# A change to a kernel

A Trainium2 kernel in raw Bass. Each change is traced through the code before it is run; then its result is given, and at the end why.

## The inputs

From the reference program:

~~~python
kernel_name = 'mk_adj_preln_d2_adj_256_6cda51'
~~~

The reference program's inputs, by name, type and shape:

~~~text
x: float32 [8, 2048, 256]
adj: int32 [2048, 2048]
L0_gnn_Wq: float32 [256, 256]
L0_gnn_bq: float32 [256]
L0_gnn_Wk: float32 [256, 256]
L0_gnn_bk: float32 [256]
L0_gnn_Wv: float32 [256, 256]
L0_gnn_bv: float32 [256]
L0_gnn_Wo: float32 [256, 256]
L0_gnn_bo: float32 [256]
L0_gnn_gamma: float32 [256]
L0_gnn_beta: float32 [256]
L1_gnn_W: float32 [256, 256]
L1_gnn_a: float32 [512, 1]
~~~

## The kernel

This version passes the check below. Parts that the changes do not touch are left out, as marked.

~~~python
from contextlib import ExitStack
import concourse.bass as bass
from concourse import mybir
F32 = mybir.dt.float32
F16 = mybir.dt.float16
BF16 = mybir.dt.bfloat16
U8 = mybir.dt.uint8
I32 = mybir.dt.int32
ALU = mybir.AluOpType
ACT = mybir.ActivationFunctionType
AX_X = mybir.AxisListType.X
RMAX = bass.bass_isa.ReduceOp.max
P = 128
# ... lines 14 to 17 left out
SLOPE = 0.2
R_CAP = 100.0
CREDIT = 16
def gnn_two_layers(nc, x, adj_t, wq_t, bq, wk_t, bk, wv_t, bv, wo_t, bo, gamma, beta, w1, a1, out):
    B, N, F = x.shape
    G = 512
    T = G // P
    NG = N // G
    NB = N // P
# ... lines 27 to 29 left out
    PAIRS = HEADS // 2
    CHUNK = 256
    CH = N // CHUNK
    CB = CHUNK // P
    SLOTS = CH * PAIRS
# ... lines 35 to 37 left out
    PROJ = 6
    W1C = F + 2
    TURNS = 7
    HC = F + 1
    kq_d = nc.dram_tensor("kq_scratch", (B + 1, 4, F, N), F16, kind="Internal").ap()
    x1_d = nc.dram_tensor("x1_scratch", (B, N, F), F32, kind="Internal").ap()
    s1_d = nc.dram_tensor("s1_scratch", (B, NB, P), F32, kind="Internal").ap()
# ... lines 45 to 47 left out
    with ExitStack() as ctx:
        def sb(name, shape, dt):
            return ctx.enter_context(nc.sbuf_tensor(name, shape, dt))
        def pb(name, shape):
            return ctx.enter_context(nc.psum_tensor(name, shape, F32))
        def sem(name):
            return ctx.enter_context(nc.semaphore(name))
# ... lines 55 to 69 left out
        ks = sb("ks", [P, HEADS, N], F16)
        v = sb("v", [P, NB, F], F32)
        h2 = sb("h2", [P, NB, HC], F32)
# ... lines 73 to 79 stand in the diff
        lim_h = limits[:, :, :, :].rearrange("p i c n -> p i (c n)")
        ht = [t.rearrange("p a n -> p (a n)").bitcast(F16).rearrange("p (s n) -> p s n", s=2)
              for t in (lim_h[:, 0:1, :], nums[:, 6:8, :])]
        qs = sb("qs", [P, 2, HEADS, G], F16)
        probs = sb("probs", [P, 4, CB * G], F32)
        kq_s = [t.rearrange("p a n -> p (a n)").bitcast(F16).rearrange("p (i k n) -> p i k n", i=4, k=KB)
                for t in (lim_h[:, 1:3, :], probs[:, 0:2, :], lim_h[:, 1:3, :], nums[:, 12:16, :])]
        presum = sb("presum", [P, 4, G], F32)
        den_s = sb("den_s", [P, G], F32)
        den_r = sb("den_r", [P, HEADS * CHH * G // P], F32)
        inv_b = sb("inv_b", [P, PAIRS, CHH, G], F32)
        acc = sb("acc", [P, PAIRS, G], F32)
        ctx_t = sb("ctx_t", [P, PAIRS, G], F32)
        tg = sb("tg", [P, T, F], F32)
        xbg = sb("xbg", [P, T, F], F32)
# ... lines 95 to 101 stand in the diff
        s2m = sb("s2m", [P, NB], F32)
        b12 = sb("b12", [P, 2, NB], F32)
        hs, hs_r = (x1g[:, :, :].rearrange("p t f -> p (t f)")[:, i * HC:(i + 1) * HC] for i in range(2))
        hs3 = sb("hs3", [P, 3, HC], BF16)
# ... lines 106 to 108 left out
        rvec = probs[:, 2:4, :].rearrange("p a n -> p (a n)")
        prob1 = probs[:, 0:2, :].rearrange("p a (c n) -> p (a c) n", c=CB)
        scaled = presum
        ps_s = [pb(f"ps_s{i}", [P, CB * G]) for i in range(2)]
        ps_n = [pb(f"ps_n{i}", [P, G]) for i in range(2)]
        ps_d = pb("ps_d", [P, G])
        ps_x = pb("ps_x", [P, G])
        kq_ps = [ps_n[0][:, :], ps_n[1][:, :], ps_s[1][:, 0:G], ps_s[1][:, G:2 * G]]
# ... lines 117 to 128 left out
        var_a = sem("var_a")
        inv_a = sem("inv_a")
        stats_a = sem("stats_a")
        h_ready = sem("h_ready")
# ... lines 133 to 167 left out
        x1_out = sem("x1_out")
        var_u = sem("var_u")
        inv_u = sem("inv_u")
        stats_u = sem("stats_u")
        h1_ready = sem("h1_ready")
        h1t_hi = sem("h1t_hi")
        s1_turned = sem("s1_turned")
        s1_taken = sem("s1_taken")
        s1_out = sem("s1_out")
        s2_max = sem("s2_max")
# ... lines 178 to 184 stand in the diff
        scaled_ready = sem("scaled_ready")
        prob1_ready = sem("prob1_ready")
# ... lines 187 to 191 left out
        chain_a, chain_t, chain_u, chain_d, chain_s = (sem(f"chain_{x}") for x in "atuds")
        counted = [
            chain_a, chain_t, chain_u, chain_d, chain_s, *x_in, var_a, inv_a, stats_a, h_ready,
# ... lines 195 to 208 stand in the diff
        DIVIDE_SECOND = dict(zip(range(3, 7), (halfs_slots(1)[i:i + 2] for i in range(0, HALF, 2))))
        def hold(eng):
            eng.nop(nofuse=True)
        wst = [xg[0][:, 0:KB, :], xg[1][:, 0:KB, :]]
# ... lines 213 to 216 left out
        def _(sp):
# ... lines 218 to 238 left out
            def load_x(b, g, gi):
                if g >= 2:
                    sp.wait_ge(h_ready, gi - 1 + CREDIT)
                sp.dma_start(xg[g % 2], rows(x, b, g)).then_inc(x_in[g % 2], 16)
            def store_projected(b, g, gi):
                sp.wait_ge(kq_ready, 4 * gi + 4 + CREDIT)
                sp.dma_start(kq_d[b, :, :, bass.ds(g * G, G)].rearrange("i (k p) n -> p (i k) n", p=P),
                             kq_s[g][:, :, :, :].rearrange("p i k n -> p (i k) n")).then_inc(kq_out[min(g, 1)], 16)
# ... lines 247 to 255 left out
            def store_x1(b, g, gi):
                sp.wait_ge(x1_ready, gi + 1 + CREDIT)
                sp.dma_start(rows(x1_d, b, g), x1g[:, :, :]).then_inc(x1_out, 16)
            def spread(b, g, gi, half):
# ... lines 260 to 271 left out
                sp.wait_ge(normed, SLOTS * gi + HALF * half + CREDIT)
                hold(sp)
                sp.wait_ge(inv_out, 16 * (hg_i + 1) + CREDIT)
                for h in range(HEADS):
                    sp.dma_start(inv_b[h % 2 * DH:(h % 2 + 1) * DH, h // 2, :, :],
                                 inv_d[b, g, half, rows_h * h:rows_h * (h + 1), :]
                                 .rearrange("r n -> (r n)").rearrange("(a c n) -> a c n", a=1, c=CHH)
                                 .to_broadcast([DH, CHH, G])).then_inc(inv_in[h // 2], 16)
# ... lines 280 to 282 left out
            def finish_projection(b, n, g0):
                store_projected(b, NG - 1, g0 + NG - 1)
                sp.wait_ge(kq_out[0], 16 * n + CREDIT)
                hold(sp)
                sp.wait_ge(kq_out[1], 16 * (NG - 1) * n + CREDIT)
                hold(sp)
                for part in range(2):
                    sp.dma_start(ks[part * DH:(part + 1) * DH, :, :],
# ... lines 291 to 300 stand in the diff
                hold(sp)
                spread(b, 0, NG * b, 0)
# ... lines 303 to 311 left out
                gl = NG * b + NG - 1
                g0 = NG * b + NG
                nb = (b + 1) % B
                load_tail(b, NG - 1, gl)
                sp.wait_ge(normed, SLOTS * gl + HALF + CREDIT)
                hold(sp)
                load_x(nb, 0, g0)
                load_x(nb, 1, g0 + 1)
                spread(b, NG - 1, gl, 1)
                load_x(nb, 2, g0 + 2)
                store_projected(b + 1, 0, g0)
                load_x(nb, 3, g0 + 3)
                store_projected(b + 1, 1, g0 + 1)
                store_x1(b, NG - 1, gl)
                store_projected(b + 1, 2, g0 + 2)
                sp.wait_ge(s1_taken, b + 1 + CREDIT)
                sp.dma_start(s1_d[b, :, :], s1t[:, :]).then_inc(s1_out, 16)
# ... lines 329 to 335 stand in the diff
                    sp.wait_ge(out_ready, 4 * gi + CREDIT)
                    sp.dma_start(x1t[:, :, :], rows(x1_d, b, g)).then_inc(x1_in, 16)
                    store_out(b, g, gi)
            sp.wait_ge(out_done, 16 * NG * B + CREDIT)
        def work_views(work):
            return (work[:, 0:6 * T].rearrange("p (t s) -> p t s", t=T), work[:, 6 * T:8 * T].rearrange("p (t s) -> p t s", t=T),
                    work[:, 8 * T:9 * T], work[:, 9 * T:10 * T], work[:, 10 * T:11 * T])
        def variances(dve, src, work, done, chain, n):
            st, mv, var, _, _ = work_views(work)
            for t in range(T):
                last = nc.vector.bn_stats(st[:, t, :], src[:, t, :])
            last.then_inc(chain, 1)
            dve.wait_ge(chain, n + 1 + CREDIT)
            hold(dve)
            for t in range(T):
                last = nc.vector.bn_aggr(mv[:, t, :], st[:, t:t + 1, :])
            last.then_inc(chain, 1)
            dve.wait_ge(chain, n + 2 + CREDIT)
            nc.vector.tensor_scalar(var, mv[:, :, 1], EPS, None, ALU.add).then_inc(done, 1)
        def inverse_deviations(work, inv, done):
            var = work_views(work)[2]
            nc.gpsimd.tensor_tensor(inv, var, minus_half[:, :], ALU.pow).then_inc(done, 1)
        def shifts(work, inv, shift, done):
            mv = work_views(work)[1]
            nc.vector.scalar_tensor_tensor(out=shift, in0=mv[:, :, 0], scalar=-1.0, in1=inv,
                                           op0=ALU.mult, op1=ALU.mult).then_inc(done, 1)
        def norm_args(inv, shift, t):
            return dict(scale=inv[:, t:t + 1], bias=shift[:, t:t + 1])
        @block.gpsimd
        def _(pool):
# ... lines 366 to 370 left out
            nc.gpsimd.memset(h2[:, :, F:HC], 1.0).then_inc(pool_set, 1)
            pool.wait_ge(const_in, 16 * 9)
            pool.wait_ge(setup_done, 1)
            def deviations_a(gi, g):
# ... lines 375 to 414 stand in the diff
        @block.vector
        def _(dve):
# ... lines 417 to 426 left out
            for i in range(4):
# ... lines 428 to 444 left out
                nc.vector.tensor_tensor(dst[:, 1, :, :], src, dst[:, 0, :, :], ALU.subtract).then_inc(step, 1)
                dve.wait_ge(step, steps[0])
                dve.sem_inc(wst_used, 1)
            for c in range(NB):
# ... lines 449 to 454 left out
            dve.wait_ge(count_done, NB)
            for i in range(2):
                last = nc.vector.tensor_scalar(no_nb[:, i * CB * G:(i + 1) * CB * G], ps_s[i][:, :], 0.5, None, ALU.is_lt)
                if i == 1:
# ... lines 459 to 470 stand in the diff
            def project(gi, g, i):
                if i < 4:
                    dve.wait_ge(kq_hi, 4 * gi + i + 1 + CREDIT)
                    w, k = 1 - i // 2, i % 2
                    nc.vector.scalar_tensor_tensor(
                        out=kq_s[g][:, 2 * (i // 2) + 1, k, :], in0=kq_ps[i], scalar=bias_qk[:, w, k:k + 1],
                        in1=kq_s[g][:, 2 * (i // 2), k, :], op0=ALU.add, op1=ALU.subtract).then_inc(kq_ready, 1)
                    return
                dve.wait_ge(proj_ready, PROJ * gi + i + 1 + CREDIT)
                for t in range(2):
                    last = nc.vector.tensor_tensor(v[:, T * g + 2 * (i - 4) + t, :], ps_d[:, t * F:(t + 1) * F],
                                                   bv_b[:, :], ALU.add)
                last.then_inc(v_ready, 1)
            def bound(gi, u):
# ... lines 485 to 488 left out
                dve.wait_ge(num_ready, SLOTS * gi + u // 2 - 1 + CREDIT)
# ... lines 490 to 493 left out
            def invert(gi, half):
                dve.wait_ge(den_in, 64 * (2 * gi + half + 1) + CREDIT)
                nc.vector.reciprocal(den_r[:, :], den_r[:, :]).then_inc(inv_ready, 1)
            def divide(gi, slots):
                for s in slots:
                    c, p = s // PAIRS, s % PAIRS
                    dve.wait_ge(inv_in[p], 32 * (2 * gi + c // CHH + 1) + CREDIT)
                    dve.wait_ge(num_taken, SLOTS * gi + s + 1 + CREDIT)
# ... lines 502 to 504 left out
                for s in slots:
                    c, p = s // PAIRS, s % PAIRS
                    n = (halfs_slots(0) + halfs_slots(1)).index(s)
                    dve.wait_ge(divided, SLOTS * gi + n + 1 + CREDIT)
                    dve.wait_ge(normed, SLOTS * gi + n + CREDIT)
# ... lines 510 to 513 left out
                    nc.vector.tensor_tensor(dst[:, p, :], acc[:, p, :], nums[:, s, :], ALU.add).then_inc(normed, 1)
            def tail_add(gi, a):
                if a == 0:
                    dve.wait_ge(residual_ready, gi + 1 + CREDIT)
                dve.wait_ge(tail_mm, TURNS * gi + a + 1 + CREDIT)
                nc.vector.tensor_tensor(tg[:, 2 * a:2 * a + 2, :],
                                        ps_x[:, :].rearrange("p (t f) -> p t f", t=2),
                                        tg[:, 2 * a:2 * a + 2, :], ALU.add).then_inc(tail_taken, 1)
            def tail_var(gi):
                dve.wait_ge(tail_taken, TURNS * gi + 2 + CREDIT)
                variances(dve, tg, lt, var_t, chain_t, 2 * gi)
            def tail_x1(gi):
                dve.wait_ge(inv_t, gi + 1 + CREDIT)
                dve.wait_ge(x1_out, 16 * gi + CREDIT)
                _, mv, _, inv, _ = work_views(lt)
                for t in range(T):
                    last = nc.vector.scalar_tensor_tensor(out=tg[:, t, :], in0=tg[:, t, :], scalar=mv[:, t, 0:1],
                                                          in1=gamma_b[:, :], op0=ALU.subtract, op1=ALU.mult)
                last.then_inc(centred, 1)
                dve.wait_ge(centred, gi + 1 + CREDIT)
                for t in range(T):
# ... lines 535 to 542 stand in the diff
                    .then_inc(tail_taken, 1)
            def attend(gi, start, prev, more):
# ... lines 545 to 547 left out
                for s in range(SLOTS):
                    if prev:
                        finish_early(gi - 1, s)
                    if s + 1 < SLOTS:
# ... lines 552 to 556 left out
                    if prev:
                        finish_step(gi - 1, s)
                    if s == HALF:
# ... lines 560 to 580 stand in the diff
                    dve.wait_ge(agg_ready, T * gi + CREDIT)
                else:
                    dve.wait_ge(prob1_used, (NB - 1) * gi + (mb - 2 if mb < 3 else mb - 3) + CREDIT)
                nc.vector.scalar_tensor_tensor(
                    out=prob1[:, mb % 4, :], in0=scaled[:, mb % 4, :], scalar=b12[:, 1, mb:mb + 1],
                    in1=mask[:, mb, bass.ds(self_g[0] * G, G)], op0=ALU.max, op1=ALU.mult).then_inc(prob1_ready, 1)
            self_g = [0]
            def emit(gi):
                dve.wait_ge(x1_in, 16 * (gi + 1) + CREDIT)
                dve.wait_ge(out_done, 16 * gi + CREDIT)
                for t in range(T):
                    dve.wait_ge(agg_ready, T * gi + t + 1 + CREDIT)
                    dve.wait_ge(out_ready, T * gi + t + CREDIT)
                    nc.vector.reciprocal(rden[:, t:t + 1], acc1[t][:, F:HC]).then_inc(chain_d, 1)
                    dve.wait_ge(chain_d, T * gi + t + 1 + CREDIT)
# ... lines 596 to 649 stand in the diff
                        aggregate(NG * b + g, mb)
                        if mb == 2:
                            emit(NG * b + g - 1)
# ... lines 653 to 664 stand in the diff
            def project(gi, g, i, n):
                if i >= 4:
                    return
                act.wait_ge(proj_ready, PROJ * gi + i + 1 + CREDIT)
                if g == 2 and i == 0:
                    act.wait_ge(kq_out[0], 16 * n + CREDIT)
                w, k = 1 - i // 2, i % 2
                nc.scalar.activation(kq_s[g][:, 2 * (i // 2), k, :], kq_ps[i], ACT.Identity,
                                     bias=bias_qk[:, w, k:k + 1]).then_inc(kq_hi, 1)
            def exp(gi, u):
                act.wait_ge(scores_ready, UNITS * gi + u + 1 + CREDIT)
                nc.scalar.activation(ps_s[u % 2][:, :], ps_s[u % 2][:, :], ACT.Exp, scale=DH ** -0.5).then_inc(exp_ready, 1)
            def take_num(gi, s):
                act.wait_ge(num_ready, SLOTS * gi + s + 1 + CREDIT)
                act.wait_ge(normed, SLOTS * gi - (HALF if s < HALF else 0) + CREDIT)
# ... lines 680 to 684 left out
            def take_kept(gi, g):
                act.wait_ge(tail_h, gi + CREDIT)
                hold(act)
                nc.scalar.copy(kept_t[:, :].unsqueeze(1), kept[:, bass.ds(g, 1), :]).then_inc(kept_ready, 1)
            def renew_h(gi):
                act.wait_ge(tail_in, 16 * (gi + 1) + CREDIT)
                act.wait_ge(kept_ready, gi + 1 + CREDIT)
                act.wait_ge(tail_mm, TURNS * (gi - 1) + 4 + CREDIT)
                for t in range(T):
                    last = nc.scalar.activation(tg[:, t, :], xbg[:, t, :], ACT.Relu, **norm_args(kept_t[:, 0:T], kept_t[:, T:2 * T], t))
                last.then_inc(tail_h, 1)
            def rectify(gi):
                act.wait_ge(stats_u, gi + 1 + CREDIT)
                for t in range(T):
                    last = nc.scalar.activation(tg[:, t, :], x1g[:, t, :], ACT.Relu,
                                                **norm_args(*work_views(lt)[3:5], t))
                last.then_inc(h1_ready, 1)
            def tail_high(gi, k):
                act.wait_ge(tail_mm, TURNS * gi + 3 + k + CREDIT)
                nc.scalar.copy(h1t[:, 0, k, :], ps_x[:, :]).then_inc(h1t_hi, 1)
            def take_features(gi, g, a):
                act.wait_ge(tail_mm, TURNS * gi + 5 + a + CREDIT)
                hold(act)
                nc.scalar.copy(h2[:, bass.ds(T * g + 2 * a, 2), 0:F], ps_x[:, :].rearrange("p (t f) -> p t f", t=2))\
                    .then_inc(tail_taken, 1)
            def take_s(gi, g):
                act.wait_ge(tail_mm, TURNS * gi + 7 + CREDIT)
                hold(act)
                nc.scalar.copy(s12[:, :, bass.ds(T * g, T)], ps_x[:, 0:2 * T].rearrange("p (t c) -> p c t", c=2))\
                    .then_inc(tail_taken, 1)
            def tail_early(gi, g, s):
                if s == 15:
                    take_features(gi, g, 1)
            def tail_step(gi, g, s):
                if s == 0:
                    take_kept(gi, g)
                if s == 2:
                    renew_h(gi)
                if s == 11:
                    rectify(gi)
                if s in (12, 13):
                    tail_high(gi, s - 12)
                if s == 14:
                    take_features(gi, g, 0)
                if s == 15:
                    take_s(gi, g)
            def expand(gi, g, c):
                act.wait_ge(probs_ready, UNITS * gi + (HEADS * (c - 2) if c >= 3 else (-HEADS, 0, -2 * HEADS)[c]) + CREDIT)
                hold(act)
                nc.scalar.activation(limit[c % 3][:, :, :], mask[:, CB * c:CB * c + CB, bass.ds(g * G, G)],
                                     ACT.Identity, scale=EXP_HI - EXP_LO, bias=exp_lo[:, :]).then_inc(limit_ready, 1)
            def attend(gi, g, start, prev, more):
# ... lines 737 to 741 left out
                for s in range(SLOTS):
# ... lines 743 to 753 left out
                    if s == SLOTS - 1:
# ... lines 755 to 760 left out
                    if prev:
                        tail_step(gi - 1, g - 1, s)
            def scale(gi, g, mb):
                act.wait_ge(prob1_ready, NB * gi + max(mb - 3, 0) + CREDIT)
# ... lines 765 to 779 stand in the diff
                hold(act)
                attend(NG * b, 0, True, False, True)
                with act.Fori(1, NG - 1) as g:
# ... lines 783 to 802 stand in the diff
        @block.tensor
        def _(pe):
            PARTS = ((0, 0), (0, 1), (1, 0))
            pe.wait_ge(step, 1)
            for c in range(NB):
                pe.wait_ge(mask_bf_ready, c + 1)
                for g in range(NG):
                    mm = nc.tensor.matmul(ps_s[g // 2][:, G * (g % 2):G * (g % 2) + G], ones_bf[:, :],
                                          mask_bf[c % 2][:, 0:N][:, g * G:(g + 1) * G],
                                          start=(c == 0), stop=(c == NB - 1))
# ... lines 813 to 819 stand in the diff
                    pe.wait_ge(probs_ready, UNITS * gi + CREDIT)
                for k in range(KB):
                    for t in range(T):
                        mm = nc.tensor.transpose(ps_s[0][:, k * G + t * P:k * G + (t + 1) * P],
                                                 hg[:, t, k * P:(k + 1) * P], ident[:, :])
                mm.then_inc(h_turned, 1)
            def project(gi, g, i):
                h = ht[g % 2]
                if i == 0:
                    pe.wait_ge(ht_ready, gi + 1 + CREDIT)
                    if g == 0:
                        pe.wait_ge(num_taken, SLOTS * gi + CREDIT)
                if i < 4:
# ... lines 833 to 835 left out
                    for k in range(KB):
                        for a, c in PARTS:
                            mm = nc.tensor.matmul(kq_ps[i], w[:, a, k, fb * P:(fb + 1) * P], h[:, c, k * G:(k + 1) * G],
# ... lines 839 to 845 left out
                for t in range(2):
                    n = 0
                    for k in range(KB):
                        for a, c in PARTS:
                            at = k * G + (2 * (i - 4) + t) * P
                            mm = nc.tensor.matmul(ps_d[:, t * F:(t + 1) * F], h[:, a, at:at + P], wqkv[2][:, c, k, :],
# ... lines 852 to 860 stand in the diff
                    pe.wait_ge(q_in[h // 2], 64 * (gi + 1) + CREDIT)
                pe.wait_ge(probs_ready, UNITS * gi + u - 1 + CREDIT)
                for cb in range(CB):
                    for part in range(2):
                        mm = nc.tensor.matmul(ps_s[u % 2][:, cb * G:(cb + 1) * G],
# ... lines 866 to 868 left out
            def context(gi, s):
                c, p = s // PAIRS, s % PAIRS
                pe.wait_ge(probs_ready, UNITS * gi + 2 * s + 2 + CREDIT)
                pe.wait_ge(num_taken, SLOTS * gi + s - 1 + CREDIT)
# ... lines 873 to 888 left out
            def tail_out(gi, a):
                if a == 0:
                    pe.wait_ge(normed, SLOTS * (gi + 1) + CREDIT)
                pe.wait_ge(tail_taken, TURNS * gi + a + CREDIT)
                for t in range(2):
                    for k in range(KB):
                        at = (2 * a + t) * P
                        mm = nc.tensor.matmul(ps_x[:, t * F:(t + 1) * F], ctx_t[:, k, at:at + P], wo[:, k, :],
                                              start=(k == 0), stop=(k == KB - 1))
                mm.then_inc(tail_mm, 1)
            def tail_turn(gi, k):
                if k == 0:
                    pe.wait_ge(h1_ready, gi + 1 + CREDIT)
                pe.wait_ge(tail_taken, TURNS * gi + 2 + k + CREDIT)
                for t in range(T):
                    mm = nc.tensor.transpose(ps_x[:, t * P:(t + 1) * P], tg[:, t, k * P:(k + 1) * P], ident[:, :])
                mm.then_inc(tail_mm, 1)
# ... lines 906 to 913 left out
            def tail_features(gi, a):
                pe.wait_ge(tail_taken, TURNS * gi + 4 + a + CREDIT)
                for t in range(2):
                    mm = project_1(ps_x[:, t * F:(t + 1) * F], 2 * a + t, slice(0, F))
                mm.then_inc(tail_mm, 1)
            def tail_s(gi):
                pe.wait_ge(tail_taken, TURNS * gi + 6 + CREDIT)
                for t in range(T):
# ... lines 922 to 932 stand in the diff
                    tail_features(gi, 0)
                if s == 15:
                    tail_s(gi)
            def attend(gi, start, prev, more):
# ... lines 937 to 939 left out
                for s in range(SLOTS):
                    if s + 1 < SLOTS:
# ... lines 942 to 946 left out
                    if prev:
                        tail_early(gi - 1, s)
                    context(gi, s)
                    if s % PAIRS == PAIRS - 1:
                        denominator(gi, s // PAIRS)
# ... lines 952 to 976 stand in the diff
                pe.wait_ge(out_ready, T * NG * b + CREDIT)
                pe.wait_ge(ks_in, 32 * (b + 1) + CREDIT)
                attend(NG * b, True, False, True)
                with pe.Fori(1, NG - 1) as g:
# ... lines 981 to 1000 stand in the diff
    import concourse.bacc as bacc
# ... lines 1002 to 1005 left out
    B, N, F = p["x"].shape
# ... lines 1007 to 1022 left out
~~~

## The check

Each version is built for the chip and then run in the instruction-level simulator with its race detector on. The run must end, and the outputs must be finite and agree with the reference within bounds. A version can fail by a data race, a semaphore race, a deadlock, NaN or inf, wrong values, a read of memory that it has not written, or a refusal by the build. The simulator fills memory that was never written with NaN and refuses most reads of bytes that still belong to an earlier tile. The race detector takes semaphore waits and drains, with what follows from them, as order. Queue order serves between TensorE's matmuls and transposes, except in the row-tile case below; on another engine it does not order a compute instruction's write after an earlier compute instruction's read, whatever the distance. It also counts as data races, when nothing orders them, two engines on one PSUM bank and 32-partition quadrant, reads included; two matmuls from different row tiles of one tiling mode into one bank and quadrant; and two Pool instructions in which different Q7 cores both read or both write the same 16 partitions, the cores being counted from each operand's start partition. A wait on an engine's compute instruction covers its earlier compute instructions. Most reads of SBUF or PSUM bytes last written under another tensor's name are refused, padding included.

## Change 1, to the kernel above

~~~diff
--- before.py
+++ after.py
@@ -73,7 +73,7 @@
         nums = sb("nums", [P, SLOTS, G], F32)
         xg = [nums[:, 2 * i:2 * i + 2, :].rearrange("p a (t f) -> p (a t) f", f=F) for i in range(2)]
         hg = nums[:, 4:6, :].rearrange("p a (t f) -> p (a t) f", f=F)
-        ln = sb("ln", [P, 16 * T], F32)
+        ln = [sb(f"ln{i}", [P, 11 * T], F32) for i in range(2)]
         kept = sb("kept", [P, NG, 2 * T], F32)
         limits = sb("limits", [P, 3, CB, G], F32)
         limit = [limits[:, i, :, :] for i in range(3)]
@@ -95,7 +95,7 @@
         x1g = sb("x1g", [P, T, F], F32)
         h1t = sb("h1t", [P, 2, KB, G], F16)
         s12 = sb("s12", [P, 2, NB], F32)
-        lt = sb("lt", [P, 16 * T], F32)
+        lt = sb("lt", [P, 11 * T], F32)
         kept_t = sb("kept_t", [P, 2 * T], F32)
         mx = sb("mx", [P, 2], F32)
         s1t = sb("s1t", [NB, P], F32)
@@ -178,7 +178,7 @@
         s2_all = sem("s2_all")
         s2m_ready = sem("s2m_ready")
         b12_ready = sem("b12_ready")
-        s1_in = sem("s1_in")
+        s1_in = [sem(f"s1_in{i}") for i in range(2)]
         s1_cap = sem("s1_cap")
         r_ready = sem("r_ready")
         hs_ready = sem("hs_ready")
@@ -195,14 +195,22 @@
             h_turned, ht_hi, ht_ready, proj_ready, kq_hi, kq_ready, *kq_out, v_ready, ks_in, *q_in, limit_ready,
             scores_ready, exp_ready, probs_ready, presum_ready, num_ready, num_taken, den_sum, den_taken, den_in, inv_ready, inv_out, *inv_in,
             divided, normed, tail_in, kept_ready, tail_h, residual_ready, tail_mm, tail_taken, var_t, inv_t, centred, x1_ready, x1_out, var_u, inv_u,
-            stats_u, h1_ready, h1t_hi, s1_turned, s1_taken, s1_out, s2_max, s2_all, s2m_ready, b12_ready, s1_in, s1_cap, r_ready,
+            stats_u, h1_ready, h1t_hi, s1_turned, s1_taken, s1_out, s2_max, s2_all, s2m_ready, b12_ready, *s1_in, s1_cap, r_ready,
             hs_ready, scaled_ready, prob1_ready, prob1_used, agg_ready, x1_in, out_ready, out_done,
         ]
         block = ctx.enter_context(nc.Block())
-        PREPARE = (0, 1, 8, 10)
-        MADE = (0, 3, 3, 2, 1, 2, 1, 0, 0, 2, 2, 2, 1, 2, 1, 1)
-        def made_at(s):
-            return range(sum(MADE[:s]), sum(MADE[:s + 1]))
+        BETWEEN = [
+            (w.rstrip("0123456789"), int(w[len(w.rstrip("0123456789")):] or 0)) for w in (
+                "stats0 stats1 shift0 invert norm0 turn0 shift1 high0 norm1 low0 make0 make1 turn1 take0 high1 "
+                "make2 take1 low1 make3 take2 residual make4 take3 stats2 take4 make5 divide0 take5 make6 make7 "
+                "shift2 norm2 divide1 take6 make8 turn2 take7 make9 high2 divide2 take8 low2 make10 take9 divide3 "
+                "take10 make11 out0 stats3 take11 add0 out1 shift3 norm3 make12 make13 add1 var take12 turn3 take13 "
+                "high3 make14 make15 x1 take14 take15 low3 var_u make16 take16 make17 shift_u take17 rectify make18 "
+                "make19 turn_h0 low_h0 turn_h1 take18 take19 low_h1 make20 features0 take20 make21 take_f0 "
+                "features1 take21 take_f1 s take_s").split()]
+        PROJECT = [x for x in BETWEEN if x[0] in ("stats", "shift", "norm", "turn", "high", "low", "make", "take")]
+        LATE = [(w, n) for n in range(sum(w == "make" for w, _ in BETWEEN), NG * PROJ) for w in ("make", "take")]
+        R_PARTS = ((0, G), (G, N))
         def halfs_slots(half):
             return [HALF * half + PAIRS * c + p for p in range(PAIRS) for c in range(CHH)]
         DIVIDE_FIRST = dict(zip(range(11, SLOTS), (halfs_slots(0)[i:j] for i, j in ((0, 1), (1, 3), (3, 5), (5, 7), (7, 8)))))
@@ -291,10 +299,13 @@
                                  kq_d[b, part, :, :].rearrange("(h d) n -> d h n", d=DH)).then_inc(ks_in, 16)
                 for pair in range(PAIRS):
                     load_q(b, 0, pair)
-            for g in range(NG):
-                load_x(0, g, g)
-                if g >= 1:
-                    store_projected(0, g - 1, g - 1)
+            load_x(0, 0, 0)
+            load_x(0, 1, 1)
+            load_x(0, 2, 2)
+            store_projected(0, 0, 0)
+            load_x(0, 3, 3)
+            store_projected(0, 1, 1)
+            store_projected(0, 2, 2)
             finish_projection(0, 1, 0)
             with sp.Fori(0, B) as b:
                 sp.wait_ge(out_done, 16 * NG * b + CREDIT)
@@ -329,7 +340,9 @@
                 sp.wait_ge(s1_out, 16 * (b + 1) + CREDIT)
                 sp.wait_ge(x1_out, 16 * (NG * b + NG) + CREDIT)
                 hold(sp)
-                sp.dma_start(rvec, s1_d[b, :, :].rearrange("m p -> (m p)").rearrange("(a n) -> a n", a=1).to_broadcast([P, N])).then_inc(s1_in, 16)
+                for i, (at, to) in enumerate(R_PARTS):
+                    sp.dma_start(rvec[:, at:to], s1_d[b, at // P:to // P, :].rearrange("m p -> (m p)")
+                                 .rearrange("(a n) -> a n", a=1).to_broadcast([P, to - at])).then_inc(s1_in[i], 16)
                 finish_projection(b + 1, b + 2, g0)
                 with sp.Fori(0, NG) as g:
                     gi = NG * b + g
@@ -375,40 +388,43 @@
                 pool.wait_ge(var_a, gi + 1 + CREDIT)
                 pool.wait_ge(pool_set, 3)
                 pool.wait_ge(kept_ready, gi - NG + 1 + CREDIT)
-                inverse_deviations(ln, kept[:, g, 0:T], inv_a)
+                inverse_deviations(ln[g % 2], kept[:, g, 0:T], inv_a)
             def tail_step(gi, s):
-                if s == 3:
+                if s == RESIDUAL:
                     pool.wait_ge(tail_h, gi + 1 + CREDIT)
                     for t in range(T):
                         nc.gpsimd.tensor_tensor(tg[:, t, :], tg[:, t, :], bo_b[:, :], ALU.add)
                     for t in range(T):
                         last = nc.gpsimd.tensor_tensor(xbg[:, t, :], xbg[:, t, :], beta_b[:, :], ALU.add)
                     last.then_inc(residual_ready, 1)
-                if s == 9:
+                if s == VAR_T:
                     pool.wait_ge(var_t, gi + 1 + CREDIT)
                     inverse_deviations(lt, work_views(lt)[3], inv_t)
-                if s == 10:
+                if s == VAR_U:
                     pool.wait_ge(var_u, gi + 1 + CREDIT)
                     inverse_deviations(lt, work_views(lt)[3], inv_u)
+            RESIDUAL, VAR_T, VAR_U = 3, 9, 11
             def attend(gi, g, tail):
                 for s in range(SLOTS):
+                    if tail:
+                        tail_step(gi - 1, s)
                     for u in (2 * s, 2 * s + 1):
                         pool.wait_ge(probs_ready, UNITS * gi + u + 1 + CREDIT)
                         pool.wait_ge(den_sum, CH * gi + s // PAIRS + CREDIT)
                         nc.gpsimd.tensor_tensor(presum[:, u % 4, :], probs[:, u % 4, 0:G],
                                                 probs[:, u % 4, G:2 * G], ALU.add).then_inc(presum_ready, 1)
-                    if tail:
-                        tail_step(gi - 1, s)
-            for g in range(NG):
-                deviations_a(g, g)
+            for task, g in PROJECT:
+                if task == "stats":
+                    deviations_a(g, g)
             with pool.Fori(0, B) as b:
                 attend(NG * b, 0, False)
                 with pool.Fori(1, NG) as g:
                     attend(NG * b + g, g, True)
-                for s in range(SLOTS):
-                    tail_step(NG * b + NG - 1, s)
-                    if s in PREPARE:
-                        deviations_a(NG * b + NG + PREPARE.index(s), PREPARE.index(s))
+                for task, n in BETWEEN:
+                    if task == "stats":
+                        deviations_a(NG * b + NG + n, n)
+                    if task in ("residual", "var", "var_u"):
+                        tail_step(NG * b + NG - 1, dict(residual=RESIDUAL, var=VAR_T, var_u=VAR_U)[task])
                 pool.wait_ge(s2_max, b + 1 + CREDIT)
                 hold(pool)
                 nc.gpsimd.partition_all_reduce(mx[:, 1:2], mx[:, 0:1], P, RMAX).then_inc(s2_all, 1)
@@ -459,12 +475,15 @@
                     last.then_inc(setup_done, 1)
                 else:
                     link(last)
-            def prepare(gi, g, xi):
+            def stats(gi, g, xi):
                 dve.wait_ge(x_in[g % 2], 16 * xi + CREDIT)
-                dve.wait_ge(h_ready, gi + CREDIT)
-                variances(dve, xg[g % 2], ln, var_a, chain_a, 2 * gi)
+                dve.wait_ge(inv_a, gi - 1 + CREDIT)
+                dve.wait_ge(stats_a, gi - 1 + CREDIT)
+                variances(dve, xg[g % 2], ln[g % 2], var_a, chain_a, 2 * gi)
+            def shift(gi, g):
                 dve.wait_ge(inv_a, gi + 1 + CREDIT)
-                shifts(ln, kept[:, g, 0:T], kept[:, g, T:2 * T], stats_a)
+                shifts(ln[g % 2], kept[:, g, 0:T], kept[:, g, T:2 * T], stats_a)
+            def low(gi, g):
                 dve.wait_ge(ht_hi, gi + 1 + CREDIT)
                 nc.vector.tensor_tensor(ht[g % 2][:, 1, :], ps_s[0][:, :], ht[g % 2][:, 0, :], ALU.subtract)\
                     .then_inc(ht_ready, 1)
@@ -535,8 +554,12 @@
                     last = nc.vector.scalar_tensor_tensor(out=x1g[:, t, :], in0=tg[:, t, :], scalar=inv[:, t:t + 1],
                                                           in1=xbg[:, t, :], op0=ALU.mult, op1=ALU.add)
                 last.then_inc(x1_ready, 1)
+            def tail_var_u(gi):
                 dve.wait_ge(x1_ready, gi + 1 + CREDIT)
                 variances(dve, x1g, lt, var_u, chain_u, 2 * gi)
+            def tail_shift(gi):
+                dve.wait_ge(inv_u, gi + 1 + CREDIT)
+                shifts(lt, *work_views(lt)[3:5], stats_u)
             def tail_low(gi, k):
                 dve.wait_ge(h1t_hi, KB * gi + k + 1 + CREDIT)
                 nc.vector.tensor_tensor(h1t[:, 1, k, :], ps_x[:, :], h1t[:, 0, k, :], ALU.subtract)\
@@ -560,21 +583,24 @@
                         invert(gi, 0)
                     divide(gi, DIVIDE_FIRST.get(s, ()))
             def finish_early(gi, s):
-                if s in (8, 9):
-                    tail_add(gi, s - 8)
+                if s == 8:
+                    tail_add(gi, 1)
                 if s in (13, 14):
                     tail_low(gi, s - 13)
             def finish_step(gi, s):
                 if s == 0:
                     invert(gi, 1)
                 divide(gi, DIVIDE_SECOND.get(s, ()))
+                if s == 7:
+                    tail_add(gi, 0)
+                if s == 8:
+                    tail_var(gi)
                 if s == 9:
-                    tail_var(gi)
+                    tail_x1(gi)
                 if s == 10:
-                    tail_x1(gi)
+                    tail_var_u(gi)
                 if s == 11:
-                    dve.wait_ge(inv_u, gi + 1 + CREDIT)
-                    shifts(lt, *work_views(lt)[3:5], stats_u)
+                    tail_shift(gi)
             def aggregate(gi, mb):
                 dve.wait_ge(scaled_ready, NB * gi + mb + 1 + CREDIT)
                 if mb == 3:
@@ -596,54 +622,73 @@
                     nc.vector.scalar_tensor_tensor(out=og[:, t, :], in0=acc1[t][:, 0:F], scalar=rden[:, t:t + 1],
                                                    in1=x1t[:, t, :], op0=ALU.mult, op1=ALU.add).then_inc(out_ready, 1)
             S_LINKS = 5
-            def prepare_next(g0, b, g):
-                prepare(g0 + g, g, NG // 2 * b + g // 2 + 1)
-            def projections(g0, js):
-                for j in js:
-                    project(g0 + j // PROJ, j // PROJ, j % PROJ)
-            prepare_next(0, 0, 0)
-            for g in range(NG):
-                if g + 1 < NG:
-                    prepare_next(0, 0, g + 1)
-                projections(0, range(PROJ * g, PROJ * (g + 1)))
+            def task_a(g0, b, task, n):
+                if task == "stats":
+                    stats(g0 + n, n, NG // 2 * b + n // 2 + 1)
+                if task == "shift":
+                    shift(g0 + n, n)
+                if task == "low":
+                    low(g0 + n, n)
+                if task == "take":
+                    project(g0 + n // PROJ, n // PROJ, n % PROJ)
+            for task, n in PROJECT + LATE:
+                task_a(0, 0, task, n)
             with dve.Fori(0, B) as b:
                 attend(NG * b, True, False, True)
                 with dve.Fori(1, NG - 1) as g:
                     attend(NG * b + g, False, True, True)
                 gl = NG * b + NG - 1
                 attend(gl, False, True, False)
-                for s in range(SLOTS):
-                    finish_early(gl, s)
-                    finish_step(gl, s)
-                    if s in PREPARE:
-                        prepare_next(gl + 1, b + 1, PREPARE.index(s))
-                    projections(gl + 1, made_at(s))
+                for task, n in BETWEEN:
+                    task_a(gl + 1, b + 1, task, n)
+                    if task == "invert":
+                        invert(gl, 1)
+                    if task == "divide":
+                        divide(gl, halfs_slots(1)[2 * n:2 * n + 2])
+                    if task == "add":
+                        tail_add(gl, n)
+                    if task == "var":
+                        tail_var(gl)
+                    if task == "x1":
+                        tail_x1(gl)
+                    if task == "var_u":
+                        tail_var_u(gl)
+                    if task == "shift_u":
+                        tail_shift(gl)
+                    if task == "low_h":
+                        tail_low(gl, n)
                 dve.wait_ge(tail_taken, TURNS * (gl + 1) + CREDIT)
                 nc.vector.tensor_reduce(mx[:, 0:1], s12[:, 1, :], AX_X, ALU.max).then_inc(s2_max, 1)
+                dve.wait_ge(s1_turned, b + 1 + CREDIT)
+                dve.wait_ge(s1_out, 16 * b + CREDIT)
+                nc.vector.tensor_copy(s1t[:, :], ps_x[0:NB, 0:P]).then_inc(s1_taken, 1)
+                for task, n in LATE:
+                    task_a(gl + 1, b + 1, task, n)
+                dve.wait_ge(s2_all, b + 1 + CREDIT)
+                nc.vector.tensor_scalar(s2m[:, :], s12[:, 1, :], mx[:, 1:2], None, ALU.subtract).then_inc(s2m_ready, 1)
+                for i, (at, to) in enumerate(R_PARTS):
+                    dve.wait_ge(s1_in[i], 16 * (b + 1) + CREDIT)
+                    nc.vector.tensor_scalar(rvec[:, at:to], rvec[:, at:to], mx[:, 1:2], R_CAP, ALU.add, ALU.min)\
+                        .then_inc(s1_cap, 1)
                 n = [0]
                 def link_b(ins):
                     n[0] += 1
                     ins.then_inc(chain_s, 1)
                     dve.wait_ge(chain_s, S_LINKS * b + n[0] + CREDIT)
-                dve.wait_ge(s1_turned, b + 1 + CREDIT)
-                dve.wait_ge(s1_out, 16 * b + CREDIT)
-                nc.vector.tensor_copy(s1t[:, :], ps_x[0:NB, 0:P]).then_inc(s1_taken, 1)
-                projections(gl + 1, range(made_at(SLOTS - 1).stop, NG * PROJ))
-                dve.wait_ge(x1_out, 16 * NG * (b + 1) + CREDIT)
-                link_b(nc.vector.tensor_reduce(hs[:, :], h2[:, :, :].rearrange("p m f -> p f m"), AX_X, ALU.add))
-                link_b(nc.vector.tensor_copy(hs3[:, 0, :], hs[:, :]))
-                link_b(nc.vector.tensor_tensor(hs_r[:, :], hs[:, :], hs3[:, 0, :], ALU.subtract))
-                link_b(nc.vector.tensor_copy(hs3[:, 1, :], hs_r[:, :]))
-                link_b(nc.vector.tensor_tensor(hs[:, :], hs_r[:, :], hs3[:, 1, :], ALU.subtract))
-                nc.vector.tensor_copy(hs3[:, 2, :], hs[:, :]).then_inc(hs_ready, 1)
-                dve.wait_ge(s2_all, b + 1 + CREDIT)
-                nc.vector.tensor_scalar(s2m[:, :], s12[:, 1, :], mx[:, 1:2], None, ALU.subtract).then_inc(s2m_ready, 1)
-                dve.wait_ge(s1_in, 16 * (b + 1) + CREDIT)
-                nc.vector.tensor_scalar(rvec, rvec, mx[:, 1:2], R_CAP, ALU.add, ALU.min).then_inc(s1_cap, 1)
+                def sum_features():
+                    dve.wait_ge(x1_out, 16 * NG * (b + 1) + CREDIT)
+                    link_b(nc.vector.tensor_reduce(hs[:, :], h2[:, :, :].rearrange("p m f -> p f m"), AX_X, ALU.add))
+                    link_b(nc.vector.tensor_copy(hs3[:, 0, :], hs[:, :]))
+                    link_b(nc.vector.tensor_tensor(hs_r[:, :], hs[:, :], hs3[:, 0, :], ALU.subtract))
+                    link_b(nc.vector.tensor_copy(hs3[:, 1, :], hs_r[:, :]))
+                    link_b(nc.vector.tensor_tensor(hs[:, :], hs_r[:, :], hs3[:, 1, :], ALU.subtract))
+                    nc.vector.tensor_copy(hs3[:, 2, :], hs[:, :]).then_inc(hs_ready, 1)
                 dve.wait_ge(b12_ready, 2 * b + 2 + CREDIT)
                 self_g[0] = 0
                 for mb in range(NB):
                     aggregate(NG * b, mb)
+                    if mb == NB // 4:
+                        sum_features()
                 with dve.Fori(1, NG) as g:
                     self_g[0] = g
                     for mb in range(NB):
@@ -653,12 +698,13 @@
                 emit(gl)
         @block.scalar
         def _(act):
-            def prepare(gi, g):
+            def norm(gi, g):
                 act.wait_ge(stats_a, gi + 1 + CREDIT)
                 act.wait_ge(h_turned, gi + CREDIT)
                 for t in range(T):
                     last = nc.scalar.activation(hg[:, t, :], xg[g % 2][:, t, :], ACT.Relu, **norm_args(kept[:, g, 0:T], kept[:, g, T:2 * T], t))
                 last.then_inc(h_ready, 1)
+            def high(gi, g):
                 act.wait_ge(h_turned, gi + 1 + CREDIT)
                 act.wait_ge(proj_ready, PROJ * (gi - 1) + CREDIT)
                 nc.scalar.copy(ht[g % 2][:, 0, :], ps_s[0][:, :]).then_inc(ht_hi, 1)
@@ -765,15 +811,16 @@
                 hold(act)
                 nc.scalar.activation(scaled[:, mb % 4, :], rvec[:, bass.ds(g * G, G)], ACT.Copy,
                                      scale=b12[:, 0, mb:mb + 1]).then_inc(scaled_ready, 1)
-            def projections(g0, js, n):
-                for j in js:
-                    project(g0 + j // PROJ, j // PROJ, j % PROJ, n)
+            def task_a(g0, b, task, n):
+                if task == "norm":
+                    norm(g0 + n, n)
+                if task == "high":
+                    high(g0 + n, n)
+                if task == "take":
+                    project(g0 + n // PROJ, n // PROJ, n % PROJ, b + 1)
             act.wait_ge(setup_done, 1)
-            prepare(0, 0)
-            for g in range(NG):
-                if g + 1 < NG:
-                    prepare(g + 1, g + 1)
-                projections(0, range(PROJ * g, PROJ * (g + 1)), 1)
+            for task, n in PROJECT + LATE:
+                task_a(0, 0, task, n)
             with act.Fori(0, B) as b:
                 act.wait_ge(kq_out[0], 16 * (b + 1) + CREDIT)
                 act.wait_ge(kq_out[1], 16 * (NG - 1) * (b + 1) + CREDIT)
@@ -783,20 +830,29 @@
                     attend(NG * b + g, g, False, True, True)
                 gl = NG * b + NG - 1
                 attend(gl, NG - 1, False, True, False)
-                for s in range(SLOTS):
-                    tail_early(gl, NG - 1, s)
-                    tail_step(gl, NG - 1, s)
-                    if s in PREPARE:
-                        prepare(gl + 1 + PREPARE.index(s), PREPARE.index(s))
-                    projections(gl + 1, made_at(s), b + 2)
-                projections(gl + 1, range(made_at(SLOTS - 1).stop, NG * PROJ), b + 2)
+                for task, n in BETWEEN:
+                    task_a(gl + 1, b + 1, task, n)
+                    if task == "residual":
+                        take_kept(gl, NG - 1)
+                        renew_h(gl)
+                    if task == "rectify":
+                        rectify(gl)
+                    if task == "turn_h":
+                        tail_high(gl, n)
+                    if task == "take_f":
+                        take_features(gl, NG - 1, n)
+                    if task == "take_s":
+                        take_s(gl, NG - 1)
+                for task, n in LATE:
+                    task_a(gl + 1, b + 1, task, n)
                 act.wait_ge(s2m_ready, b + 1 + CREDIT)
                 nc.scalar.activation(b12[:, 0, :], s2m[:, :], ACT.Exp).then_inc(b12_ready, 1)
                 nc.scalar.activation(b12[:, 1, :], s2m[:, :], ACT.Exp, scale=SLOPE).then_inc(b12_ready, 1)
-                act.wait_ge(s1_cap, b + 1 + CREDIT)
-                nc.scalar.activation(rvec, rvec, ACT.Exp, scale=1.0 - SLOPE).then_inc(r_ready, 1)
+                for i, (at, to) in enumerate(R_PARTS):
+                    act.wait_ge(s1_cap, 2 * b + i + 1 + CREDIT)
+                    nc.scalar.activation(rvec[:, at:to], rvec[:, at:to], ACT.Exp, scale=1.0 - SLOPE).then_inc(r_ready, 1)
                 act.wait_ge(b12_ready, 2 * b + 2 + CREDIT)
-                act.wait_ge(r_ready, b + 1 + CREDIT)
+                act.wait_ge(r_ready, 2 * b + 2 + CREDIT)
                 with act.Fori(0, NG) as g:
                     for mb in range(NB):
                         scale(NG * b + g, g, mb)
@@ -813,7 +869,7 @@
                 mm.then_inc(count_done, 1)
             pe.wait_ge(pool_set, 3)
             pe.wait_ge(setup_done, 1)
-            def prepare(gi, g):
+            def turn(gi, g):
                 pe.wait_ge(h_ready, gi + 1 + CREDIT)
                 pe.wait_ge(ht_ready, gi + CREDIT)
                 if g == 0:
@@ -852,9 +908,11 @@
                                                   start=(n == 0), stop=(n == 3 * KB - 1))
                             n += 1
                 mm.then_inc(proj_ready, 1)
-            def projections(g0, js):
-                for j in js:
-                    project(g0 + j // PROJ, j // PROJ, j % PROJ)
+            def task_a(g0, task, n):
+                if task == "turn":
+                    turn(g0 + n, n)
+                if task == "make":
+                    project(g0 + n // PROJ, n // PROJ, n % PROJ)
             def score(gi, u):
                 h, c = u % HEADS, u // HEADS
                 if c == 0 and h % 2 == 0:
@@ -922,11 +980,13 @@
                     mm = project_1(ps_x[:, 2 * t:2 * t + 2], t, slice(F, W1C))
                 mm.then_inc(tail_mm, 1)
             def tail_early(gi, s):
+                if s == 7:
+                    tail_out(gi, 0)
                 if s == 15:
                     tail_features(gi, 1)
             def tail_step(gi, s):
-                if s in (7, 8):
-                    tail_out(gi, s - 7)
+                if s == 7:
+                    tail_out(gi, 1)
                 if s in (12, 13):
                     tail_turn(gi, s - 12)
                 if s == 14:
@@ -952,25 +1012,22 @@
                     if prev:
                         tail_step(gi - 1, s)
             def aggregate(gi, g, mb):
-                if mb == 0:
-                    for t in range(T):
+                pe.wait_ge(prob1_ready, NB * gi + mb + 1 + CREDIT)
+                for t in range(T):
+                    if mb == 0:
                         pe.wait_ge(out_ready, T * (gi - 1) + t + 1 + CREDIT)
+                    if mb == NB - 1:
                         for i in range(3):
                             nc.tensor.matmul(acc1[t], no_nb[:, bass.ds(g * G + t * P, P)], hs3[:, i, :],
-                                             start=(i == 0), stop=False)
-                pe.wait_ge(prob1_ready, NB * gi + mb + 1 + CREDIT)
-                for t in range(T):
+                                             start=False, stop=False)
                     mm = nc.tensor.matmul(acc1[t], prob1[:, mb % 4, t * P:(t + 1) * P], h2[:, mb, :],
-                                          start=False, stop=(mb == NB - 1))
+                                          start=(mb == 0), stop=(mb == NB - 1))
                     if mb == NB - 1:
                         mm.then_inc(agg_ready, 1)
                     elif t == T - 1:
                         mm.then_inc(prob1_used, 1)
-            prepare(0, 0)
-            for g in range(NG):
-                if g + 1 < NG:
-                    prepare(g + 1, g + 1)
-                projections(0, range(PROJ * g, PROJ * (g + 1)))
+            for task, n in PROJECT + LATE:
+                task_a(0, task, n)
             with pe.Fori(0, B) as b:
                 pe.wait_ge(v_ready, 2 * (NG * b + NG) + CREDIT)
                 pe.wait_ge(kq_ready, 4 * (NG * b + NG) + CREDIT)
@@ -981,20 +1038,27 @@
                     attend(NG * b + g, False, True, True)
                 gl = NG * b + NG - 1
                 attend(gl, False, True, False)
-                for s in range(SLOTS):
-                    tail_early(gl, s)
-                    tail_step(gl, s)
-                    if s in PREPARE:
-                        prepare(gl + 1 + PREPARE.index(s), PREPARE.index(s))
-                    projections(gl + 1, made_at(s))
+                for task, n in BETWEEN:
+                    task_a(gl + 1, task, n)
+                    if task == "out":
+                        tail_out(gl, n)
+                    if task == "turn_h":
+                        tail_turn(gl, n)
+                    if task == "features":
+                        tail_features(gl, n)
+                    if task == "s":
+                        tail_s(gl)
                 pe.wait_ge(tail_taken, TURNS * (gl + 1) + CREDIT)
                 nc.tensor.transpose(ps_x[0:NB, 0:P], s12[:, 0, :], ident[:, :]).then_inc(s1_turned, 1)
-                projections(gl + 1, range(made_at(SLOTS - 1).stop, NG * PROJ))
+                for task, n in LATE:
+                    task_a(gl + 1, task, n)
                 pe.wait_ge(kq_ready, 4 * (gl + 1 + NG) + CREDIT)
-                pe.wait_ge(hs_ready, b + 1 + CREDIT)
                 hold(pe)
                 with pe.Fori(0, NG) as g:
                     for mb in range(NB):
+                        if mb == NB - 1:
+                            pe.wait_ge(hs_ready, b + 1 + CREDIT)
+                            hold(pe)
                         aggregate(NG * b + g, g, mb)
 def kernel(**inputs):
     import numpy as np
~~~

### Trace

1. Hunks in order.
 - `ln` becomes two tensors of 11*T columns and `lt` shrinks to 11*T.
 - `s1_in` becomes two semaphores.
 - `PREPARE`/`MADE` give way to the parsed list `BETWEEN`, with `PROJECT`, `LATE` and `R_PARTS` = (0,512),(512,2048).
 - SP: the first loads are unrolled and the `rvec` load is split in two.
 - Pool: `tail_step` moves ahead of the presums, VAR_U goes from 10 to 11, and the between section follows `BETWEEN`.
 - DVE: `prepare` splits into `stats`/`shift`/`low`; `tail_var_u` and `tail_shift` are split off; the tail steps move; `sum_features` moves inside the aggregation.
 - ACT: `norm`/`high`, the task loop, and `rvec` exp in two parts.
 - PE: `turn`, the task loop, `tail_out` one step earlier, and the hs3 matmuls at the last `mb`.

2. Sizes. `work_views` uses columns up to `11 * T`, so 11*T columns suffice for `ln[i]` and `lt`. With T = 4 and F32, `ln` goes from 256 to 2 x 176 bytes and `lt` from 256 to 176, a net +16 bytes per partition. The `counted` list takes `*s1_in`, so both new semaphores receive their credit in the same way as `*x_in`.

3. Can `stats` for gi overwrite live data in `ln[g % 2]`? The earlier user is gi-2. `dve.wait_ge(inv_a, gi - 1 + CREDIT)` covers Pool's read of `var` for gi-2, and `dve.wait_ge(stats_a, gi - 1 + CREDIT)` covers the shift's read of `mv`. NG = 4 is even, so parity holds across batches. At gi = 0 both waits ask 15 against a start of 16 and pass at once.

4. Split `rvec`. `R_PARTS` reads s1_d rows 0:4 and 4:16 into columns 0:512 and 512:2048. DVE waits `s1_in[i]` at 16*(b+1), and two `s1_cap` increments come per batch. ACT waits 2b+1 and 2b+2, then `r_ready` at 2b+2. For b = 0 these are 17, 18 and 18 with the credit, which match the increments.

5. Late hs3. PE waits `hs_ready` at `mb == NB - 1`; DVE runs `sum_features` after mb = 4, so no cycle forms there. The accumulators now begin with `start=(mb == 0)`, and the three hs3 matmuls come with `start=False`, before the `stop` one. Is the prior use of the banks still ordered with `hs_ready` gone from the front? `prob1_ready` comes from DVE after its projection takes and the `s1t` copy, and a wait on it covers those. The aliasing of `acc1` is declared in left-out lines and is not judged. `x1_out` is no longer awaited by DVE before mb 0, but `s1_in` follows SP's `x1_out` wait.

6. Moved steps in `attend`. PE issues out0 early at s = 7, after the divides of DVE at s = 3..6 have raised `normed`. DVE's add0 at the end of s = 7 raises `tail_taken`, on which PE's out1 at the end of s = 7 waits; DVE takes add1 early at s = 8, `tail_var` follows, and Pool's VAR_T waits at the start of s = 9. DVE's `tail_x1` at s = 9, `tail_var_u` at 10 and Pool's VAR_U at the start of 11 follow in the same fashion. On these printed waits the chain moves forward. Here `tail_x1` is called directly by `if s == 9:`.

7. The parse of `BETWEEN`. Each word w becomes `(w.rstrip("0123456789"), int(w[len(...):] or 0))`. Samples by hand: "stats0" gives ("stats", 0); "take12" gives ("take", 12); "turn_h1" gives ("turn_h", 1); "var_u" gives ("var_u", 0); "s" gives ("s", 0); "take_f0" gives ("take_f", 0). The words "... make14 make15 x1 take14 ..." hold one whose name itself ends in a digit: "x1" gives ("x", 1).

8. Does DVE still meet that entry? Its dispatch is `if task == "x1": tail_x1(gl)`. The task string is "x", so the comparison is false. `task_a` tests only stats, shift, low and take, and no branch on any engine names "x". So `tail_x1(gl)` is never emitted in the between section, and no error is raised by the Python.

9. What depends on it? Only `tail_x1` holds `last.then_inc(x1_ready, 1)` among the printed lines, and its name marks that tail's output. In batch 0, gl = 3. The attends of g = 1, 2, 3 run `tail_x1` for gi = 0, 1, 2, so `x1_ready` reaches 16 + 3 = 19. The "var_u" entry then runs `tail_var_u(3)`, whose first line is `dve.wait_ge(x1_ready, gi + 1 + CREDIT)`, that is 3 + 1 + 16 = 20. No instruction raises 19 to 20. DVE stops for ever.

10. Who else stops? SP's `store_x1(b, NG - 1, gl)` waits for the same 20. Pool's "var_u" task waits for `var_u` at 20, which the stopped DVE never raises. ACT's `rectify` waits for `stats_u`, PE's `turn_h0` for `h1_ready`. Every engine ends at a wait whose producer sits behind the missing instruction.

11. Could another path supply the increment? The next batch's `tail_x1` lies behind the same DVE wait, and the first projection uses `PROJECT`, which drops "x" entries. None can.

12. Is a failure met earlier on this path? Elements before "var_u" in DVE's list: stats, shift, low, take, divides, add0, add1 and var. Divides in four pairs give `normed` to 64+16 before "out0"; `tail_add` 0 and 1 follow `out0` and `out1`; kq_s[3] (nums 12:16) is first written at take18, behind make18, which PE issues after its `normed` wait in out0. No unordered pair shows up before the stop.

13. Weighing. The buffer, `s1_in` and hs3 changes close on their printed waits. The mis-parsed "x1" is certain on every schedule, since it removes the only producer of the fourth `x1_ready` increment in the first batch. The forecast is a hang: DVE waiting for `x1_ready` at 20 while it stands at 19.

Verdict before the run: it deadlocks (chance of passing: 3 in 100).

### Result

The version deadlocked.

~~~text
DeadlockException: Deadlock detected!
simulate(): machine quiescent with 38 timeline(s) still parked — deadlock:
  core 0 I-1165: parked on SemWait { wait: SyncWait { sync_type: semaphore, id: 157, ant_name: Some("var_u"), wait_mode: sem_ge_reg, wait_value: None, wait_reg: Some("Pool_tmp_1137") }, receive_overhead_ns: 35 }
  core 0 I-3042: parked on SemWait { wait: SyncWait { sync_type: semaphore, id: 155, ant_name: Some("x1_ready"), wait_mode: sem_ge_reg, wait_value: None, wait_reg: Some("DVE_tmp_2771") }, receive_overhead_ns: 7 }
  core 0 I-4702: parked on SemWait { wait: SyncWait { sync_type: semaphore, id: 159, ant_name: Some("stats_u"), wait_mode: sem_ge_reg, wait_value: None, wait_reg: Some("Activation_tmp_4567") }, receive_overhead_ns: 8 }
  core 0 I-579: parked on SemWait { wait: SyncWait { sync_type: semaphore, id: 155, ant_name: Some("x1_ready"), wait_mode: sem_ge_reg, wait_value: None, wait_reg: Some("SP_tmp_576") }, receive_overhead_ns: 0 }
[cut]
~~~

## Trying a fix

Steps 7 to 9 found it: DVE's I-3042 is parked on `x1_ready` because the parsed task "x" misses `if task == "x1":`; SP's I-579, Pool's I-1165 and ACT's I-4702 follow. The dispatch must name "x". Other digit-ended words match their branches. The message is cut.

~~~diff
--- before.py
+++ after.py
@@ -650,5 +650,5 @@
                     if task == "var":
                         tail_var(gl)
-                    if task == "x1":
+                    if task == "x":
                         tail_x1(gl)
                     if task == "var_u":
~~~

DVE now emits `tail_x1(gl)` before "var_u", so `x1_ready` reaches 20 in batch 0 and the four parked engines can go on. No memory or semaphore is added. The new risk lies behind the old stop: the rest of `BETWEEN`, the split `rvec` exponentials and the late `hs3` matmuls have not yet run. Their printed waits close, but left-out waits and bank aliases leave some doubt. Chance of passing: 86 in 100.

The patched version passed the check.

The pass confirms the cause: with the comparison at "x", the between section emits `tail_x1(gl)`, the fourth increment arrives, and nothing behind the old stop failed in this check. The patched version was not run on a chip. The patch cures the fault by restoring the missing instructions; it adds no wait beyond those inside `tail_x1`, and gives up no part of the change. The word list could be mended instead, by a name and a comparison that end in no digit; the entry's number 1 stays unused.

## Why change 1 failed

The rule comes from the code: a wait needs an instruction that raises its semaphore, and a word that no branch matches emits none. Before the change the between section called `finish_step(gl, s)`, which reached `tail_x1` through `if s == 10:`, so no name had to survive a parse. A chip would hang too; the Trainium skill's "Debugging Trainium Hangs" names unsatisfiable semaphore waits as a cause.

The trace in hindsight. The forecast was right. Steps 7 to 9 decided it: the parse of "x1", the comparison that it fails, and 19 against 20. Steps 9 and 10 named the four waits that the message shows: DVE's in step 9, and those of SP, Pool and ACT in step 10.

Step 10's place for PE is doubtful: the shown part of the message has no PE wait, and PE likely stops before `turn_h0`, at make17, which writes the same `ps_d` columns as make16, while DVE's take16 stands behind the stopped "var_u"; the wait itself would be in left-out lines. Step 1 is loose on `tail_out`: out1 moves from s = 8 to s = 7, but out0 only moves from the end of s = 7 to its early part. Step 12's list of DVE's entries leaves out `invert`.

Step 5 left the declaration of `acc1` to left-out lines, and step 2 took the credit for `*s1_in` from the `counted` list alone, since the lines that hand it out are not printed. The patched version differs from the failing one only in one comparison. Its pass shows that the `ln` pair, the split `s1_in`, the later hs3 matmuls and the moved tail steps hold together in this check; no run tested any of them alone. The trace named no second fault, and the run showed none.

To carry over. Where a change drives several engines' code from a list of words split into name and number, put every word through the split and match the result against each branch, especially a name that itself ends in a digit. An entry that matches no branch vanishes without an error and can take an increment that a later wait needs with it.
